# A change to a kernel

A Trainium2 kernel in raw Bass. Each change is traced through the code before it is run; then its result is given, and at the end why.

## The inputs

The reference program's inputs, by name, type and shape:

~~~text
x: float32 [8, 112, 256]
ctx_1024: float32 [8, 375, 256]
g_xattn: float32 [2]
g_ffn: float32 [2]
L0_xattn_Wq: float32 [256, 256]
L0_xattn_Wkv: float32 [256, 512]
L0_xattn_Wp: float32 [256, 256]
L0_xattn_bp: float32 [256]
L0_xattn_ln_g: float32 [16]
L0_xattn_ln_b: float32 [16]
L0_ffn_weight: float32 [256, 256]
L0_ffn_aux_weight1: float32 [256, 256]
L0_ffn_aux_weight2: float32 [256, 256]
L0_ffn_bias: float32 [256]
L1_xattn_Wq1: float32 [256, 512]
L1_xattn_Wk1: float32 [256, 512]
L1_xattn_Wv1: float32 [256, 512]
L1_xattn_Wk2: float32 [256, 512]
L1_xattn_Wv2: float32 [256, 512]
L1_xattn_Wo: float32 [512, 256]
L1_xattn_bo: float32 [256]
L1_ffn_gate_w: float32 [8, 256]
L1_ffn_gate_up_proj: float32 [8, 2048, 256]
L1_ffn_down_proj: float32 [8, 256, 1024]
~~~

## The kernel

This version passes the check below. Parts that the changes do not touch are left out, as marked.

~~~python
import numpy as np
import concourse.bass as bass
from concourse import mybir
from contextlib import ExitStack
F = mybir.dt.float32
FR = mybir.dt.float32r
I32 = mybir.dt.int32
U32 = mybir.dt.uint32
ALU = mybir.AluOpType
ACT = mybir.ActivationFunctionType
AX = mybir.AxisListType
NB, NQ, NC, D = 8, 112, 375, 256
H0, H1 = 16, 8
NT = NB * NQ
NE, NI = 8, 1024
KT1 = [(0, 112), (112, 125), (237, 125), (362, 125)]
KT0 = [(0, 125), (125, 125), (250, 125)]
EPS = 1e-5
class Queue:
    def __init__(self, sem):
        self.sem, self.n, self.items, self.guard = sem, 0, [], []
    def put(self, make, *waits):
        self.n += 1
        self.items.append((make, flat(waits), (self.sem, 1)))
        return (self.sem, self.n)
    def dma(self, count, make, *waits):
        count.n += 16
        self.items.append((make, flat(waits), (count.sem, 16)))
        return (count.sem, count.n)
    def control(self, make):
        self.items.append((make, None, None))
    def issue(self, eng):
        seen = [{}]
        for make, waits, inc in self.items:
            if waits is None:
                make(eng, seen)
                continue
            for sem, value in waits:
                if seen[-1].get(sem.name, 0) < value:
                    eng.wait_ge(sem, value)
                    seen[-1][sem.name] = value
            make(eng).then_inc(*inc)
def f_(ap):
    return ap.bitcast(F)
def matmul3(e, out, a, b, start, stop):
    (ah, al), (bh, bl) = a, b
    e.matmul(out, ah, bh, start=start, stop=False)
    e.matmul(out, ah, bl, start=False, stop=False)
    return e.matmul(out, al, bh, start=False, stop=stop)
class Count:
    def __init__(self, sem):
        self.sem, self.n = sem, 0
def flat(x):
    if x is None:
        return []
    if isinstance(x, list) or (isinstance(x, tuple) and not (len(x) == 2 and isinstance(x[1], int))):
        return [t for y in x for t in flat(y)]
    return [x]
class Ring:
    def __init__(self, slots):
        self.slots, self.idle, self.free = list(slots), list(range(len(slots))), [[] for _ in slots]
    def take(self):
        k = self.idle.pop(0)
        return self.slots[k], self.free[k], k
    def release(self, k, *tokens):
        self.free[k] = flat(tokens)
        self.idle.append(k)
def build(nc, A, out):
    ctx = ExitStack()
    with ctx:
        def sb(name, shape, dt=F):
            return ctx.enter_context(nc.sbuf_tensor(name, shape, dt))
        def sem(name):
            return ctx.enter_context(nc.semaphore(name))
        def overlay(size, *groups):
            made = {}
            for group in groups:
                with ExitStack() as own:
                    for name, n, dt in group:
                        made[name] = own.enter_context(nc.sbuf_tensor(name, [128, n], dt))
            sb(groups[0][0][0] + "_all", [128, size])
            return made
        pe, act, dve, pool, sp = (Queue(sem(n)) for n in ("s_pe", "s_act", "s_dve", "s_pool", "s_sp"))
        ps = ctx.enter_context(nc.psum_tensor("ps", [128, 8, 512], F))
        ident = sb("ident", [128, 128])
        X = sb("X", [NQ, NB, D])
        XN = sb("XN", [NQ, NB, D])
        st = sb("st", [NQ, NB, 6])
        mv = sb("mv", [NQ, NB, 2])
        ve = sb("ve", [NQ, NB])
        rstd = sb("rstd", [NQ, NB])
        mhalf = sb("mhalf", [128, 48])
# ... lines 93 to 95 left out
        B = overlay(30720,
# ... lines 97 to 104 left out
        def tile(name, *shape):
            a = B[name][0:shape[0], :]
            if len(shape) == 3:
                a = a.rearrange("p (a b) -> p a b", a=shape[1])
            if len(shape) == 4:
                a = a.rearrange("p (a b c) -> p a b c", a=shape[1], b=shape[2])
            return a
        CT, ZT = tile("CT", 128, 2, 3000), tile("ZT", 128, 1024)
        QM = [tile(f"QM{i}", 128, H0, NQ) for i in range(2)]
# ... lines 114 to 116 left out
        KK = [tile(f"KK{i}", 128, 8, 488) for i in range(2)]
        QL = [tile(f"QL{i}", 128, 2, 8, NQ) for i in range(2)]
        VV = [tile(f"VV{i}", 125, 4, 512) for i in range(2)]
        W1 = {n: tile(n, 128, 2, 512) for n in w1n}
        WO = tile("WO", 128, 4, 256)
        WR, WL = [B[f"WR{i}"] for i in range(3)], [B[f"WL{i}"] for i in range(3)]
        WH = [B[f"WH{i}"] for i in range(2)]
        WS, XGf = overlay(3584, [("WS", 3584, F)], [("XGf", 2048, FR)]).values()
        XTf, XTo = overlay(1792, [("XT", 1792, F)], [("XTo", 1536, FR)]).values()
        XT = XTf[:, :].rearrange("p (a b) -> p a b", a=2)
        def cols(o, a, b):
            return WS[:, o:o + a * b].rearrange("p (a b) -> p a b", a=a)
        Wq0, Wkv, Wp = cols(0, 2, 256), cols(512, 2, 512), cols(1536, 2, 256)
        FW = [cols(2048 + 512 * i, 2, 256) for i in range(3)]
        GW = sb("GW", [128, 2, NE])
# ... lines 132 to 134 left out
        PF = sb("P", [128, 1536])
        P = PF[0:NQ, :].rearrange("p (a b) -> p a b", a=3)
        PT = sb("PT", [128, 8, 448])
# ... lines 138 to 147 left out
        def load(q, make, *waits):
            nsem[0] += 1
            return q.dma(Count(sem(f"s_in{nsem[0]}")), make, *waits)
        l_x = load(sp, lambda e: e.dma_start(X[:, :, :], A["x"].rearrange("b p d -> p b d")))
        l_wq = load(sp, lambda e: e.dma_start(Wq0[:, :, :], A["L0_xattn_Wq"].rearrange("(k p) n -> p k n", p=128)))
# ... lines 153 to 170 left out
        xs = nc.dram_tensor("xs", [NE * NT, D], F).ap()
        ys = nc.dram_tensor("ys", [NE * NT, D], F).ap()
# ... lines 173 to 175 left out
        def zero_fill(*waits):
            for dst in (xs, ys):
                dz = dst.rearrange("(p r) d -> p (r d)", p=128)
                for i in range(14):
                    t = sp.dma(n_z, lambda e, i=i, dz=dz: e.dma_start(dz[:, i * 1024:(i + 1) * 1024], ZT), c_z, waits)
            zeroed.append(t)
# ... lines 182 to 187 left out
        c = dve.put(lambda e: e.tensor_copy(mk[:, 0:1], mi[:, 1:2]), c)
        c = dve.put(lambda e: e.tensor_scalar(mk[:, 1:2], mk[:, 0:1], 1.0 / 16, None, ALU.mult), c)
        c_mk = dve.put(lambda e: e.tensor_scalar(mk[:, 0:1], mk[:, 1:2], -1.0, 1.0, ALU.mult, ALU.add), c)
        c_tb = dve.put(lambda e: e.memset(ps[:, 2:4, :], 0.0))
        c_v1, c_kp = [], []
        for i in range(2):
            c = pool.put(lambda e, i=i: e.memset(V0[i], 0.0))
            v0h = V0[i].rearrange("p b (h d) -> p (b h) d", d=32)
            c_v1.append(pool.put(lambda e, v0h=v0h: e.memset(v0h[:, :, 16:17], 1.0), c))
            c_kp.append(dve.put(lambda e, i=i: e.tensor_copy(K0[i][:, :, 375:376], ZT[:, 0:8].unsqueeze(2)), c_z))
        c_tg = act.put(lambda e: e.activation(tg[:, :], gt[:, :], ACT.Tanh), l_gx, l_gf)
        c_g4 = dve.put(lambda e: e.tensor_scalar(G4, G, 4.0, None, ALU.mult), l_gb)
        c_b4 = dve.put(lambda e: e.tensor_scalar(B4, Bt, 4.0, None, ALU.mult), l_gb2)
        def center(W, load_tok):
            toks = []
            for k in range(2):
                w = W[:, k, 0:256].rearrange("p (h d) -> p h d", d=16)
                s, u = S2[:, 0:16], S2[:, 16:32]
                a = dve.put(lambda e, w=w, s=s: e.tensor_reduce(s, w, AX.X, ALU.add), load_tok, toks)
                b = dve.put(lambda e, s=s, u=u: e.tensor_scalar(u, s, 1.0 / 16, None, ALU.mult), a, toks)
                c = dve.put(lambda e, w=w, u=u: e.tensor_tensor(
                    w, w, u.unsqueeze(2).to_broadcast([128, 16, 16]), ALU.subtract), b)
                toks = [c]
            return toks
# ... lines 212 to 216 left out
        def later(fn):
            pending.append(fn)
        def run_pending():
            now, pending[:] = pending[:], []
            for fn in now:
                fn()
        def norm_stats(b, *waits):
            a = dve.put(lambda e: e.bn_stats(st[:, b, :], X[:, b, :]), waits)
            a = dve.put(lambda e: e.bn_aggr(mv[:, b, :], st[:, b, :]), a, waits)
            a = pool.put(lambda e: e.tensor_scalar(ve[:, b:b + 1], mv[:, b, 1:2], EPS, None, ALU.add), a)
            rsw[b] = pool.put(lambda e: e.tensor_tensor(rstd[:, b:b + 1], ve[:, b:b + 1], mhalf[0:NQ, 0:1], ALU.pow),
                              a, c_mh)
        def norm_apply(b):
            xnw[b] = dve.put(lambda e: e.tensor_scalar(XN[:, b, :], X[:, b, :], mv[:, b, 0:1], rstd[:, b:b + 1],
                                                       ALU.subtract, ALU.mult), rsw[b], xnr.get(b))
        def transposed(b):
            bk, fr, r = misc.take()
            for k in range(2):
                t = pe.put(lambda e, k=k: e.transpose(ps[:, bk, k * NQ:(k + 1) * NQ],
                                                      XN[:, b, k * 128:(k + 1) * 128], ident[0:NQ, 0:NQ]),
                           xnw[b], fr, c_id)
            xnr[b] = t
            def copied():
                c = act.put(lambda e: e.activation(XT[:, :, b * NQ:(b + 1) * NQ],
                                                   ps[:, bk, 0:2 * NQ].rearrange("p (k n) -> p k n", k=2), ACT.Copy),
                            t, xtr.get(b))
                misc.release(r, c)
                xtw[b] = c
            later(copied)
# ... lines 246 to 248 left out
        def head_norm(get, n, g, be_, store):
            st_ = {}
            def products():
                bk, r, t = get()
                k, kfr, rk = knq.take()
                i, fr, ri = sqq.take()
                def squares():
                    a = act.put(lambda e: e.activation(sq[0:n, i, :], ps[0:n, bk, 0:256], ACT.Square), t, fr)
                    c = act.put(lambda e: e.activation(kn[0:n, k, :], ps[0:n, bk, 0:256], ACT.Copy), t, kfr)
                    misc.release(r, a, c)
                    def stats():
                        b = dve.put(lambda e: e.tensor_reduce(
                            ss[0:n, i, :], sq[0:n, i, :].rearrange("p (h d) -> p h d", d=16), AX.X, ALU.add), a, fr)
                        d = pool.put(lambda e: e.tensor_scalar(sv[0:n, i, :], ss[0:n, i, :], 1.0 / 16, EPS,
                                                               ALU.mult, ALU.add), b, fr)
                        d = pool.put(lambda e: e.tensor_tensor(sr[0:n, i, :], sv[0:n, i, :], mhalf[0:n, 0:16],
                                                               ALU.pow), d, c_mh)
                        st_["sq"] = (i, ri, k, rk, b, c, d)
                    later(stats)
                later(squares)
            def scaled():
                i, ri, k, rk, b, c, d = st_["sq"]
                v = kn[0:n, k, :].rearrange("p (h d) -> p h d", d=16)
                a = dve.put(lambda e: e.tensor_tensor(
                    v, v, sr[0:n, i, :].unsqueeze(2).to_broadcast([n, 16, 16]), ALU.mult), c, d)
                sqq.release(ri, a, b)
                a = pool.put(lambda e: e.tensor_tensor(kn[0:n, k, :], kn[0:n, k, :], g[0:n, :], ALU.mult),
                             a, l_gb, c_g4)
                a = pool.put(lambda e: e.tensor_tensor(kn[0:n, k, :], kn[0:n, k, :], be_[0:n, :], ALU.add),
                             a, l_gb2, c_b4)
                st_["kn"] = (k, rk, a)
            def parts():
                k, rk, a = st_["kn"]
                s, hfr, rs = hlq.take()
                x = kn[0:n, k, :].rearrange("p (g d) -> p g d", d=32).unsqueeze(2).to_broadcast([n, 8, 2, 32])
                if g is G:
                    o = KHL[0:n, s, :, :].rearrange("p g (r v d) -> p g r v d", r=2, v=2)
                    hi, lo = o[:, :, :, 0, :], o[:, :, :, 1, :]
                else:
                    o = KHL[0:n, s, :, :].rearrange("p g (v r d) -> p g v r d", r=2, v=2)
                    hi, lo = o[:, :, 0, :, :], o[:, :, 1, :, :]
                a = act.put(lambda e: e.activation(hi.bitcast(FR), x, ACT.Copy), a, hfr)
                def low():
                    c = dve.put(lambda e: e.tensor_tensor(lo, x, hi, ALU.subtract), a, hfr)
                    knq.release(rk, a, c)
                    store([a, c], s, rs)
                later(lambda: later(low))
            return products, scaled, parts
        events = {}
        def at(step, fn):
            events.setdefault(step, []).append(fn)
        def kv_plan(b):
            buf = b % 2
            qk[b], vv[b] = [], []
            lct = l_ct[0 if b < 1 else 1]
            hl = {}
            def key_products(j):
                off = b * NC + j * 125
                bk, fr, r = misc.take()
                for k in range(2):
                    t = pe.put(lambda e, k=k: e.matmul(ps[0:125, bk, 0:256], CT[:, k, off:off + 125],
                                                       Wkv[:, k, 0:256], start=(k == 0), stop=(k == 1)),
                               lct, w_kv, fr)
                return bk, r, t
            def query_products():
                bk, fr, r = misc.take()
                for k in range(2):
                    t = pe.put(lambda e, k=k: e.matmul(ps[0:NQ, bk, 0:256], XT[:, k, b * NQ:(b + 1) * NQ],
                                                       Wq0[:, k, :], start=(k == 0), stop=(k == 1)),
                               xtw[b], w_q, fr)
                xtr[b] = t
                return bk, r, t
            def values(j):
                off = b * NC + j * 125
                bk, fr, r = misc.take()
                for k in range(2):
                    t = pe.put(lambda e, k=k: e.matmul(ps[0:125, bk, 0:256], CT[:, k, off:off + 125],
                                                       Wkv[:, k, 256:512], start=(k == 0), stop=(k == 1)),
                               lct, w_kv, fr)
                def copied():
                    v = act.put(lambda e: e.activation(
                        V0[buf][:, j, :].rearrange("p (h d) -> p h d", d=32)[:, :, 0:16],
                        ps[0:125, bk, 0:256].rearrange("p (h d) -> p h d", d=16), ACT.Copy),
                        t, c_v1, vfree[b - 2] if b > 1 else None)
                    misc.release(r, v)
                    vv[b].append(v)
                later(copied)
            def spread(j, c):
                tok, s, rs = hl[j]
                m = NQ if j is None else 125
                bk, fr, r = misc.take()
                for g in range(4):
                    t = pe.put(lambda e, g=g: e.transpose(ps[:, bk, g * m:(g + 1) * m], KHL[0:m, s, 4 * c + g, :],
                                                          ident[0:m, 0:m]), tok, fr)
                if c:
                    hlq.release(rs, t)
                src = ps[:, bk, 0:4 * m].rearrange("p (g n) -> p g n", g=4)
                free_ = sfree.get(b - 2)
                def copied():
                    if j is None:
                        qv = QM[buf].rearrange("p (g w) n -> p g w n", w=2)
                        w = [act.put(lambda e: e.activation(qv[:, 4 * c:4 * c + 4, 0, :], src, ACT.Copy,
                                                            scale=mk[:, 0:1]), t, c_mk, free_)]
                        def second():
                            w.append(dve.put(lambda e: e.tensor_scalar(
                                qv[:, 4 * c:4 * c + 4, 1, :], src, mk[:, 1:2], None, ALU.mult), t, c_mk, w, free_))
                            misc.release(r, w)
                            qk[b].extend(w)
                        later(second)
                        return
                    o = K0[buf][:, 4 * c:4 * c + 4, j * 125:(j + 1) * 125]
                    if c == 0:
                        w = act.put(lambda e: e.activation(o, src, ACT.Copy), t, free_)
                    else:
                        w = dve.put(lambda e: e.tensor_copy(o, src), t, free_)
                    misc.release(r, w)
                    qk[b].append(w)
                later(copied)
            base = H0 * (b - 1)
            for j, when in ((0, -8), (1, -4), (None, 0), (2, 4)):
                get = query_products if j is None else (lambda j=j: key_products(j))
                n, g, be_ = (NQ, G4, B4) if j is None else (125, G, Bt)
                steps = head_norm(get, n, g, be_, lambda tok, s, rs, j=j: hl.update({j: (tok, s, rs)}))
                for fn, d in zip(steps, (0, 5, 7)):
                    at(base + when + d, fn)
                for c in range(2):
                    at(base + when + 10 + c, lambda j=j, c=c: spread(j, c))
            at(base - 4, lambda: norm_stats(b, l_x))
            at(base - 3, lambda: norm_apply(b))
            at(base - 2, lambda: transposed(b))
            for j, when in enumerate((5, 8, 13)):
                at(base + when, lambda j=j: values(j))
        def kv1_gen(b, over):
            n, buf = NB + b, b % 2
            kf = [sfree[n - 2], over]
            qk[n], vv[n] = [], []
            xb = XT[:, :, b * NQ:(b + 1) * NQ]
            if b < 2:
                qk[n].append(dve.put(lambda e: e.tensor_copy(KK[buf][:, :, 487:488], mhalf[:, 0:8].unsqueeze(2)),
                                     kf, c_mh))
            for f in range(4):
                bk, fr, r = misc.take()
                for k in range(2):
                    t = pe.put(lambda e, k=k, f=f, bk=bk: e.matmul(
                        ps[:, bk, NQ:487], W1["Wk2"][:, k, f * 128:(f + 1) * 128], CT[:, k, b * NC:(b + 1) * NC],
                        start=(k == 0), stop=(k == 1)), fr, l_w1["Wk2"], l_ct)
                for k in range(2):
                    t = pe.put(lambda e, k=k, f=f, bk=bk: e.matmul(
                        ps[:, bk, 0:NQ], W1["Wk1"][:, k, f * 128:(f + 1) * 128], xb[:, k, :],
                        start=(k == 0), stop=(k == 1)), fr, l_w1["Wk1"], xtw[b])
                def copied(f=f, bk=bk, r=r, t=t):
                    half_ = [(slice(64 * i, 64 * i + 64), slice(64 - 64 * i, 128 - 64 * i)) for i in range(2)]
                    a = [act.put(lambda e, i=i, hi=hi: e.activation(
                        KK[buf][hi, 2 * f + i, 0:487], ps[hi, bk, 0:487], ACT.Copy), t, kf)
                        for i, (hi, lo) in enumerate(half_)]
                    c = [dve.put(lambda e, i=i, hi=hi, lo=lo: e.tensor_tensor(
                        KK[buf][lo, 2 * f + i, 0:487], ps[hi, bk, 0:487], f_(KK[buf][hi, 2 * f + i, 0:487]),
                        ALU.subtract), a[i], kf) for i, (hi, lo) in enumerate(half_)]
                    qk[n].extend(a + c)
                    misc.release(r, c)
# ... lines 409 to 411 left out
            for f in range(4):
                for k in range(2):
                    t = pe.put(lambda e, k=k, f=f, bk=bk: e.matmul(
                        ps[:, bk, f * NQ:(f + 1) * NQ], W1["Wq1"][:, k, f * 128:(f + 1) * 128], xb[:, k, :],
                        start=(k == 0), stop=(k == 1)), fr, l_w1["Wq1"], xtw[b])
            qf = [kf, vfree[n - 2]] if b == 0 else kf
            def q_copied(bk=bk, r=r, t=t):
                for i in range(2):
# ... lines 420 to 432 left out
            yield
            vf = [vfree[n - 2], over, zeroed]
            for j in range(4):
                bk, fr, r = misc.take()
                rows = NQ if j == 0 else 125
                for k in range(2):
                    if j == 0:
# ... lines 440 to 442 left out
                        xtr[b] = t
                    else:
                        off = b * NC + (j - 1) * 125
                        t = pe.put(lambda e, k=k, bk=bk, off=off: e.matmul(
                            ps[0:125, bk, :], CT[:, k, off:off + 125], W1["Wv2"][:, k, :],
                            start=(k == 0), stop=(k == 1)), fr, l_w1["Wv2"], l_ct)
                def v_copied(j=j, bk=bk, r=r, t=t, rows=rows):
                    c = act.put(lambda e: e.activation(VV[buf][0:rows, j, :], ps[0:rows, bk, :], ACT.Copy), t, vf)
                    misc.release(r, c)
                    vv[n].append(c)
                later(v_copied)
                yield
        SR, TR = Ring([0, 1]), Ring([2, 3])
        PR, PTR = Ring([0, 1, 2]), Ring(range(8))
        MR = Ring([0, 1, 2])
# ... lines 458 to 460 left out
        HA = S2[:, 2048:2496].rearrange("p (i c n) -> p i c n", i=2, c=2)
        HB = S2[:, 2496:2944].rearrange("p (i c n) -> p i c n", i=2, c=2)
        def shape_of(n):
            return (0, n, H0, KT0, 4, NC) if n < NB else (1, n - NB, H1, KT1, 2, NQ + NC)
        def stage_s(n, h):
            layer, b, heads, kts, group, nk = shape_of(n)
            buf = b % 2
            bk, fr, r = SR.take()
            if layer == 0:
                t = pe.put(lambda e: e.matmul(ps[0:NQ, bk, 0:376], QM[buf][:, h, :], K0[buf][:, h // 2, :],
                                              start=True, stop=True), fr, qk[n], c_kp)
            else:
                for v in range(2):
                    t = pe.put(lambda e, v=v: e.matmul(ps[0:NQ, bk, 0:488], QL[buf][:, v, h, :], KK[buf][:, h, :],
# ... lines 475 to 481 left out
            if layer == 0:
                a = act.put(lambda e: e.activation(P[:, p, 0:nk], ps[0:NQ, bk, 0:nk], ACT.Exp,
                                                   bias=nm[:, m:m + 1]), a, pfr)
            else:
                a = act.put(lambda e: e.activation(P[:, p, 0:nk], ps[0:NQ, bk, 0:nk], ACT.Exp,
                                                   bias=nm[:, m:m + 1], accum_out=rsum[:, buf, h:h + 1]),
# ... lines 488 to 491 left out
        def stage_t(n, h):
            layer, _, _, kts = shape_of(n)[:4]
            a, p, pr = info[("p", n, h)]
            bk, fr, r = TR.take()
            for j, (o, w) in enumerate(kts):
                t = pe.put(lambda e, j=j, o=o, w=w: e.transpose(
                    ps[0:w, bk, j * NQ:(j + 1) * NQ], P[:, p, o:o + w], ident[0:NQ, 0:NQ]), a, fr, c_tb)
# ... lines 499 to 501 left out
            if h % 2 == 0 or (layer == 0 and h % 4 != 1):
                c = act.put(lambda e: e.activation(PT[0:125, s, 0:w], ps[0:125, bk, 0:w], ACT.Copy), t, pfr)
            else:
                c = dve.put(lambda e: e.tensor_copy(PT[0:125, s, 0:w], ps[0:125, bk, 0:w]), t, pfr)
            TR.release(r, c)
            info[("t", n, h)] = (c, s, sr_)
        def stage_v(n, h0):
            layer, b, heads, kts, group, nk = shape_of(n)
            buf = b % 2
            if layer == 0:
                for j, (o, w) in enumerate(kts):
                    for i in range(group):
                        h = h0 + i
                        c, s, sr_ = info[("t", n, h)]
                        t = pe.put(lambda e, j=j, i=i, s=s, h=h: e.matmul(
                            ps[32 * i:32 * i + 32, 4, (h // 4) * NQ:(h // 4) * NQ + NQ],
                            V0[buf][:, j, h * 32:h * 32 + 32], PT[0:125, s, j * NQ:(j + 1) * NQ],
                            start=(j == 0), stop=(j == 2), tile_position=(0, 32 * i)), c, obfree[0], vv[n])
            else:
                for i in range(group):
                    h = h0 + i
                    c, s, sr_ = info[("t", n, h)]
                    for j, (o, w) in enumerate(kts):
                        t = pe.put(lambda e, j=j, s=s, h=h, w=w: e.matmul(
                            ps[0:NQ, 4, h * 64:(h + 1) * 64], PT[0:w, s, j * NQ:(j + 1) * NQ],
# ... lines 527 to 530 left out
            if h0 + group == heads:
                vfree[n] = t
                return tail_gen(n, t)
            return None
        def residual(b, bk, bi, gi, t, r, tanh=False):
            i = b % 2
# ... lines 537 to 539 left out
            def added(a=a):
                a = dve.put(lambda e: e.scalar_tensor_tensor(X[:, b, :], tt[:, i, :], tg[0:NQ, gi:gi + 1],
                                                             X[:, b, :], ALU.mult, ALU.add), a, c_tg, xnw[b])
                ttf[i] = a
                norm_stats(b, a)
            def tanhed():
                c = act.put(lambda e: e.activation(tt[:, i, :], tt[:, i, :], ACT.Tanh), a)
                later(lambda: added(c))
            if tanh:
                later(tanhed)
            else:
                added()
        def tail_gen(n, t):
# ... lines 553 to 599 left out
            yield
            for _ in range(2 if layer == 0 else 0):
                yield
            norm_apply(b)
            yield
            transposed(b)
# ... lines 606 to 613 left out
            for stage, dst, free_ in ((0, HA[:, i], haf), (1, HB[:, i], hbf)):
# ... lines 615 to 624 left out
                if stage == 0:
                    xtr[b] = t
                else:
                    haf[i] = t
                cur, src = c, dst
# ... lines 630 to 639 left out
            yield
            for _ in range(2 if layer == 0 else 0):
                yield
            norm_apply(b)
            yield
            transposed(b)
        R = {n: sb("r_" + n, [NQ, NB, NE]) for n in ("p", "e1", "o1", "e2", "o2", "p2", "m", "t", "u")}
        r1 = {n: sb("q_" + n, [NQ, NB]) for n in ("mx", "z", "v1", "v2", "a", "b", "w1", "w2", "s1", "s2", "d")}
        i1, i2 = sb("i1", [NQ, NB], U32), sb("i2", [NQ, NB], U32)
        cnt = sb("cnt", [NQ, NE], I32)
        dec = sb("dec", [NQ, NE])
        ebase = sb("ebase", [NQ, NE])
        base_ = sb("base", [NQ, 2, NE])
        ebi = sb("ebi", [NQ, 2, NE], I32)
        tri, ones = sq[0:NQ, 0, 0:NQ], sq[0:NQ, 1, 0:NQ]
        n_sc = Count(sem("s_scatter"))
        con, base_tok, scattered, w_toks = {}, [None], [None], []
        V = lambda f, *w: dve.put(f, *w)
        def router_constants():
            c1 = pool.put(lambda e: e.iota(ebi[:, 0, :], pattern=[[NT, NE]], base=0, channel_multiplier=0))
            c2 = pool.put(lambda e: e.iota(ebi[:, 1, :], pattern=[[-1, NE]], base=NE, channel_multiplier=0))
            c1 = pool.put(lambda e: e.tensor_copy(ebase[:, :], ebi[:, 0, :]), c1)
            con["dec"] = pool.put(lambda e: e.tensor_copy(dec[:, :], ebi[:, 1, :]), c2)
            base_tok[0] = pool.put(lambda e: e.tensor_copy(base_[:, 0, :], ebase[:, :]), c1)
            con["ones"] = c3 = pool.put(lambda e: e.memset(ones[:, :], 1.0), qk[NB - 1])
            con["tri"] = pool.put(lambda e: e.affine_select(out=tri[:, :], in_=ones[:, :], compare_op=ALU.is_ge,
                                                            fill=0.0, base=-1, pattern=[[1, NQ]],
                                                            channel_multiplier=-1), c3)
        def route(b):
# ... lines 669 to 675 left out
            a = V(lambda e: e.tensor_reduce(q["mx"], ps[0:NQ, bk, 0:8], AX.X, ALU.max), t)
            a = V(lambda e: e.tensor_scalar(r["t"], ps[0:NQ, bk, 0:8], q["mx"], None, ALU.subtract), a)
            misc.release(rr, a)
            a = act.put(lambda e: e.activation(r["u"], r["t"], ACT.Exp), a)
            yield
            a = V(lambda e: e.tensor_reduce(q["z"], r["u"], AX.X, ALU.add), a)
            a = V(lambda e: e.reciprocal(q["d"], q["z"]), a)
            a = V(lambda e: e.tensor_scalar(r["p"], r["u"], q["d"], None, ALU.mult), a)
            def first_of(src, v, eq, mx, oh, a):
                a = V(lambda e: e.tensor_reduce(v, src, AX.X, ALU.max), a)
                a = V(lambda e: e.scalar_tensor_tensor(eq, src, v, dec[:, :], ALU.is_equal, ALU.mult), a, con["dec"])
                a = V(lambda e: e.tensor_reduce(mx, eq, AX.X, ALU.max), a)
                return V(lambda e: e.tensor_scalar(oh, eq, mx, None, ALU.is_equal), a)
            a = first_of(r["p"], q["v1"], r["e1"], q["a"], r["o1"], a)
            a = V(lambda e: e.scalar_tensor_tensor(r["p2"], r["o1"], -2.0, r["p"], ALU.mult, ALU.add), a)
# ... lines 691 to 716 left out
            for i_, tok in zip((i1, i2), slots):
                scattered[0] = pool.dma(n_sc, lambda e, i_=i_: e.indirect_dma_start(
                    xs, bass.IndirectOffsetOnAxis(ap=i_[:, b:b + 1], axis=0), XN[:, b, :], None),
                    tok, xnw[b], zeroed)
        lag_t, lag_v = 2, 4
        items = [(n, h) for n in range(2 * NB) for h in range(shape_of(n)[2])]
        first = {n: items.index((n, 0)) for n in range(2 * NB)}
        for b in range(NB):
            kv_plan(b)
        at(first[1] + 1, lambda: zero_fill(qk[1]))
        for b in range(NB):
            g, base = [None], first[NB + b - 1]
            def begin(b=b, g=g):
                g[0] = kv1_gen(b, qk[NB - 1] if b < 2 else [])
            def more(g=g):
                next(g[0], None)
            whens = (0, 2, 4, 5, 7, 9, 10, 12, 14) if b == 0 else (0, 1, 2, 3, 4, 4, 5, 6, 7)
            at(base + whens[0], begin)
            for w in whens:
                at(base + w, more)
        at(first[NB] + 1, router_constants)
        pre_free = []
        at(first[2 * NB - 1], lambda: pre_free.append((pe.sem, pe.n)))
        tails = []
        for s in range(min(events), len(items) + lag_v + 1):
# ... lines 742 to 746 left out
            if 0 <= s - lag_v < len(items):
                n2, h2 = items[s - lag_v]
                group = shape_of(n2)[4]
                if h2 % group == group - 1:
                    g = stage_v(n2, h2 - group + 1)
                    if g is not None:
                        next(g)
                        tails.append(g)
            for g in list(tails):
                if next(g, 0) == 0:
                    tails.remove(g)
            for fn in events.get(s, ()):
                fn()
        big_free = [vfree[2 * NB - 1]]
        wfree_ = {i: pre_free if i < 5 else big_free for i in range(6)}
        while tails or pending:
            run_pending()
            for g in list(tails):
                if next(g, 0) == 0:
                    tails.remove(g)
        big_free = [(pe.sem, pe.n)]
        wfree_[5] = big_free
        xt3 = list(xtw.values())
        ln3 = list(xnw.values())
        w_sem = [Count(sem(f"s_wg{i}")) for i in range(9)]
        wraw, wl = {}, {}
        wread = {}
        def load_expert(e_):
            i = e_ % 3
            for c, (o, n, src) in enumerate(((0, 2048, A["gupT"][e_, :, 0:2048]), (2048, 2048, A["gupT"][e_, :, 2048:4096]),
                                             (4096, 2048, A["dwnT"][e_]))):
                wraw[(e_, c)] = sp.dma(w_sem[3 * i + c], lambda e, o=o, n=n, src=src: e.dma_start(WR[i][:, o:o + n], src),
                                       wfree_[min(3 * e_ + c, 5)] if e_ < 2 else big_free, wread.get(e_ - 3))
        def split_piece(e_, c, first_=False):
            cs = slice(c * 1024, (c + 1) * 1024)
            w, l, h = WR[e_ % 3][:, cs], WL[e_ % 3][:, cs], WH[e_ % 2][:, cs]
            a = act.put(lambda e: e.activation(h, w, ACT.Copy), wraw[(e_, c // 2)], wread.get(e_ - 2))
            q = pool if c % 2 and not first_ else dve
            b = q.put(lambda e: e.tensor_tensor(l, w, f_(h), ALU.subtract), a)
            wl.setdefault(e_, {})[c] = b
        load_expert(0)
        load_expert(1)
        load_expert(2)
        n_tok = V(lambda e: e.tensor_tensor(cnt[:, :], base_[:, 0, :], ebase[:, :], ALU.subtract), base_tok[0])
        sct = scattered[0]
        n_xg = [Count(sem(f"s_xg{i}")) for i in range(5)]
        n_y = [Count(sem(f"s_y{i}")) for i in range(4)]
        begun = [(dve.sem, dve.n), (act.sem, act.n)]
        PTf = PT[:, :, :].rearrange("p a b -> p (a b)")
        HS = PTf[:, 0:1024]
        SG, H32 = (PTf[:, o:o + 1024].rearrange("p (a b) -> p a b", a=2) for o in (1024, 2048))
        HT = HTf[:, 0:3072].rearrange("p (j v n) -> p j v n", j=3, v=2)
        HTo = (HTf[:, 3072:4096], XTo[:, 0:1024])
        XGT = XGf[:, :].rearrange("p (j v n) -> p j v n", j=2, v=2)
        XGTo = XTo[:, 1024:1536].rearrange("p (v n) -> p v n", v=2)
        YS = cols(2048, 4, 256)
        XG = PF[:, 0:1280].rearrange("p (a b) -> p a b", a=5)
        pairs, slots_h = Ring([(0, 1), (2, 3), (4, 7)]), Ring([0, 1, 2])
        halves = Ring([0, 1])
        ybank = [list(begun), list(begun)]
        for ring in (pairs, slots_h, halves):
            ring.free = [list(begun) for _ in ring.free]
        xgfree, xtf, ysf, tl, unit = {}, {}, {}, {}, {}
        def tile_load(row, xi):
            return sp.dma(n_xg[xi], lambda e: e.dma_start(XG[:, xi, :], xs[row:row + 128, :]),
                          sct, xgfree.get(xi), big_free)
        def load_pair(e_):
            tl[e_] = [tile_load(e_ * NT + t_ * 128, 2 * (e_ % 2) + t_) for t_ in range(2)]
        def x_in(e_):
            j = e_ % 2
            (bk, _), fr, r = pairs.take()
            for t_ in range(2):
                for k in range(2):
                    t = pe.put(lambda e, k=k, t_=t_: e.transpose(
                        ps[:, bk, k * 256 + t_ * 128:k * 256 + t_ * 128 + 128],
                        XG[:, 2 * j + t_, k * 128:(k + 1) * 128], ident[:, :]), tl[e_], fr)
                xgfree[2 * j + t_] = t
            a = act.put(lambda e: e.activation(XGT[:, j, 0, :], ps[:, bk, :], ACT.Copy), t, xtf.get(j), begun)
            c = dve.put(lambda e: e.tensor_tensor(XGT[:, j, 1, :], ps[:, bk, :], f_(XGT[:, j, 0, :]), ALU.subtract),
                        a, xtf.get(j))
            pairs.release(r, c)
            tl[("x", e_)] = [a, c]
        def up(e_, dc):
            j = e_ % 2
            banks, fr, r = pairs.take()
            for part_ in range(2):
                for c2 in range(2):
                    for k in range(2):
                        o = k * 2048 + part_ * 1024 + (2 * dc + c2) * 128
                        t = pe.put(lambda e, k=k, o=o, part_=part_, c2=c2: matmul3(
                            e, ps[:, banks[part_], c2 * 256:(c2 + 1) * 256],
                            [WH[e_ % 2][:, o:o + 128], WL[e_ % 3][:, o:o + 128]],
                            [XGT[:, j, v, k * 256:(k + 1) * 256] for v in range(2)], k == 0, k == 1),
                            tl[("x", e_)], fr, wl[e_][o // 1024])
                if part_ == 0:
                    tgate = t
            if dc == 3:
                xtf[j] = t
            i, hfr, rh = halves.take()
            s_ = act.put(lambda e: e.activation(SG[:, i, :], ps[:, banks[0], :], ACT.Silu), tgate, hfr)
            m = dve.put(lambda e: e.tensor_tensor(H32[:, i, :], SG[:, i, :], ps[:, banks[1], :], ALU.mult),
                        s_, t, hfr)
            pairs.release(r, s_, m)
            unit[(e_, dc)] = (i, rh, m)
        def up_split(e_, dc):
            i, rh, m = unit[(e_, dc)]
            s_, fr, r = slots_h.take()
            a = act.put(lambda e: e.activation(HT[:, s_, 0, :], H32[:, i, :], ACT.Copy), m, fr)
            c = dve.put(lambda e: e.tensor_tensor(HT[:, s_, 1, :], H32[:, i, :], f_(HT[:, s_, 0, :]), ALU.subtract),
                        a, fr)
            halves.release(rh, a, c)
            unit[(e_, dc)] = (s_, r, [a, c])
        def down(e_, dc):
            s_, r, toks = unit[(e_, dc)]
            last = []
            for t_ in range(2):
                for c2 in range(2):
                    o, w = c2 * 256 + t_ * 128, 4096 + (2 * dc + c2) * 256
                    t = pe.put(lambda e, t_=t_, c2=c2, o=o, w=w: matmul3(
                        e, ps[:, 5 + t_, 0:256], [HT[:, s_, v, o:o + 128] for v in range(2)],
                        [WH[e_ % 2][:, w:w + 256], WL[e_ % 3][:, w:w + 256]],
                        dc == 0 and c2 == 0, dc == 3 and c2 == 1), toks, ybank[t_], wl[e_][4 + dc // 2])
                last.append(t)
            slots_h.release(r, t)
            if dc == 3:
                for t_ in range(2):
                    y_out(last[t_], 5 + t_, 2 * (e_ % 2) + t_, e_ * NT + t_ * 128)
        def y_out(t, bk, i, row):
            if i % 2:
                c = act.put(lambda e: e.activation(YS[:, i, :], ps[:, bk, 0:256], ACT.Copy), t, ysf.get(i))
            else:
                c = dve.put(lambda e: e.tensor_copy(YS[:, i, :], ps[:, bk, 0:256]), t, ysf.get(i))
            ybank[bk - 5] = [c]
            ysf[i] = sp.dma(n_y[i], lambda e: e.dma_start(ys[row:row + 128, :], YS[:, i, :]), c)
        def extra_tile(e_, t_):
            row = e_ * NT + t_ * 128
            l = tile_load(row, 4)
            for k in range(2):
                t = pe.put(lambda e, k=k: e.transpose(ps[:, 5, k * 128:(k + 1) * 128],
                                                      XG[:, 4, k * 128:(k + 1) * 128], ident[:, :]), l, ybank[0],
                           (act.sem, act.n), (dve.sem, dve.n))
            xgfree[4] = t
            a = act.put(lambda e: e.activation(XGTo[:, 0, :], ps[:, 5, 0:256], ACT.Copy), t)
            c = dve.put(lambda e: e.tensor_tensor(XGTo[:, 1, :], ps[:, 5, 0:256], f_(XGTo[:, 0, :]), ALU.subtract), a)
            hs = []
            for q in range(2):
                for part_ in range(2):
                    bk = 2 * q + part_
                    for k in range(2):
                        o = k * 2048 + part_ * 1024 + q * 512
                        t = pe.put(lambda e, k=k, o=o, bk=bk: matmul3(
                            e, ps[:, bk, :], [XGTo[:, v, k * 128:(k + 1) * 128] for v in range(2)],
                            [WH[e_ % 2][:, o:o + 512], WL[e_ % 3][:, o:o + 512]], k == 0, k == 1), c, a)
                s_ = act.put(lambda e, q=q: e.activation(SG[:, q, :], ps[:, 2 * q, :], ACT.Silu), t)
                hs.append(dve.put(lambda e, q=q: e.tensor_tensor(
                    HS[:, q * 512:(q + 1) * 512], SG[:, q, :], ps[:, 2 * q + 1, :], ALU.mult), s_, t))
            cs = []
            for q, bk in ((0, 4), (1, 7)):
                for k in range(4):
                    kk = 4 * q + k
                    t = pe.put(lambda e, kk=kk, k=k, bk=bk: e.transpose(
                        ps[:, bk, k * 128:(k + 1) * 128], HS[:, kk * 128:(kk + 1) * 128], ident[:, :]), hs[q])
                o = slice(q * 512, (q + 1) * 512)
                a = act.put(lambda e, o=o, bk=bk: e.activation(HTo[0][:, o], ps[:, bk, :], ACT.Copy), t)
                c = dve.put(lambda e, o=o, bk=bk: e.tensor_tensor(HTo[1][:, o], ps[:, bk, :], f_(HTo[0][:, o]),
                                                                  ALU.subtract), a)
                cs.append([a, c])
            for k in range(8):
                t = pe.put(lambda e, k=k: matmul3(
                    e, ps[:, 6, 0:256], [HTo[v][:, k * 128:(k + 1) * 128] for v in range(2)],
                    [WH[e_ % 2][:, 4096 + k * 256:4352 + k * 256], WL[e_ % 3][:, 4096 + k * 256:4352 + k * 256]],
                    k == 0, k == 7), cs[k // 4], ybank[1])
            y_out(t, 6, 2 * (e_ % 2) + 1, row)
        engines = (pe, act, dve, sp)
        def skip_unless(count_above, e_, body):
            counts = [c for c in n_xg + n_y]
            before = [(q, q.n) for q in engines] + [(c, c.n) for c in counts]
            for q in engines:
                def begin(eng, seen, q=q):
                    if seen[-1].get(n_tok[0].name, 0) < n_tok[1]:
                        eng.wait_ge(*n_tok)
                        seen[-1][n_tok[0].name] = n_tok[1]
                    v = eng.value_load(cnt[0:1, e_:e_ + 1], min_val=0, max_val=NT)
                    g = ExitStack()
                    g.enter_context(eng.If(v > count_above))
                    q.guard.append(g)
                    seen.append(dict(seen[-1]))
# ... lines 934 to 936 left out
            for q in engines:
                own = [(q, dict_n(before, q), q.n)]
                if q is sp:
                    own += [d for d in delta if d[0] in counts]
                def end(eng, seen, q=q, own=own):
                    q.guard.pop().close()
                    seen.pop()
                    with eng.Else():
                        for c, a_, b_ in own:
                            if b_ > a_:
                                eng.wait_ge(c.sem, a_)
                                eng.sem_inc(c.sem, b_ - a_)
                q.control(end)
        def dict_n(before, q):
            return [n for c, n in before if c is q][0]
        def overflow(e_, t_):
            def body():
                extra_tile(e_, t_)
                if t_ < 6:
                    overflow(e_, t_ + 1)
            skip_unless(128 * t_, e_, body)
        def all_over():
            toks = [(q.sem, q.n) for q in (pe, act, dve)]
            for ring in (pairs, slots_h, halves):
                for f in ring.free:
                    f += toks
            for k in (0, 1):
                ybank[k] = ybank[k] + toks
        load_pair(0)
        load_pair(1)
        for c in range(6):
            split_piece(0, c, True)
        x_in(0)
        units = [(e_, dc) for e_ in range(NE) for dc in range(4)]
        for i in range(len(units) + 2):
            if i < len(units):
                e_, dc = units[i]
                up(e_, dc)
                if dc == 2 and e_ + 1 < NE:
                    x_in(e_ + 1)
                    if e_ + 2 < NE:
                        load_pair(e_ + 2)
            if 1 <= i <= len(units):
                up_split(*units[i - 1])
            if i >= 2:
                p_, pdc = units[i - 2]
                down(p_, pdc)
                if pdc == 3:
                    overflow(p_, 2)
                    all_over()
                    wread[p_] = (pe.sem, pe.n)
                    if p_ + 3 < NE:
                        load_expert(p_ + 3)
            if i < len(units) and dc >= 1 and e_ + 1 < NE:
                split_piece(e_ + 1, 2 * dc - 2)
                split_piece(e_ + 1, 2 * dc - 1)
        ylast = list(ysf.values())
        n_g = [Count(sem(f"s_g{i}")) for i in range(4)]
        n_o = Count(sem("s_out"))
        yfree = {}
        ot = None
        Y2 = XT.rearrange('p a b -> p (a b)')[:, 0:1024].rearrange('p (a b) -> p a b', a=4)
        OUT = X
        for b in range(NB):
            g = []
            for c_, i_ in enumerate((i1, i2)):
                s_ = (2 * b + c_) % 4
                g.append(pool.dma(n_g[s_], lambda e, b=b, s_=s_, i_=i_: e.indirect_dma_start(
                    Y2[0:NQ, s_, :], None, ys, bass.IndirectOffsetOnAxis(ap=i_[:, b:b + 1], axis=0)),
                    ylast, yfree.get(s_)))
            s0, s1 = (2 * b) % 4, (2 * b + 1) % 4
            i = b % 2
            a = V(lambda e, b=b, i=i, s0=s0: e.tensor_scalar(tt[:, i, :], Y2[0:NQ, s0, :], r1["w1"][:, b:b + 1], None,
                                                             ALU.mult), g[0], w_toks, yfree.get("t%d" % i),
                  ttf[i])
            a = V(lambda e, b=b, i=i, s1=s1: e.scalar_tensor_tensor(
                tt[:, i, :], Y2[0:NQ, s1, :], r1["w2"][:, b:b + 1], tt[:, i, :], ALU.mult, ALU.add), a, g[1])
            yfree[s0] = yfree[s1] = a
# ... lines 1015 to 1021 left out
        block.sync(lambda e: sp.issue(e))
        block.gpsimd(lambda e: pool.issue(e))
        block.scalar(lambda e: act.issue(e))
        block.vector(lambda e: dve.issue(e))
        block.tensor(lambda e: pe.issue(e))
def kernel(**inputs):
    import concourse.bacc as _bacc
    from concourse.bass_utils import run_bass_kernel_spmd as _run
    a = {k: np.asarray(v) for k, v in inputs.items()}
    host = {n: a[n] for n in a if n not in ("ctx_1024", "L0_xattn_ln_g", "L0_xattn_ln_b", "L1_ffn_gate_w",
                                            "L1_ffn_gate_up_proj", "L1_ffn_down_proj")}
    host["ctxT"] = a["ctx_1024"].reshape(NB * NC, D).T
    host["lng16"] = np.tile(a["L0_xattn_ln_g"], 16)
    host["lnb16"] = np.tile(a["L0_xattn_ln_b"], 16)
    host["gate_wT"] = a["L1_ffn_gate_w"].T
    host["gupT"] = a["L1_ffn_gate_up_proj"].reshape(NE, 2 * NI, 2, 128).transpose(0, 3, 2, 1).reshape(NE, 128, 4096)
    host["dwnT"] = a["L1_ffn_down_proj"].reshape(NE, D, 8, 128).transpose(0, 3, 2, 1).reshape(NE, 128, 2048)
    nc = _bacc.Bacc("TRN2", target_bir_lowering=False, num_devices=1)
    arrays, args = {}, {}
    for name, v in host.items():
        v = np.ascontiguousarray(v)
        arrays[f"in_{name}"] = v
        args[name] = nc.dram_tensor(f"in_{name}", v.shape, mybir.dt.from_np(v.dtype), kind="ExternalInput").ap()
    out = nc.dram_tensor("out_0", (NB, NQ, D), F, kind="ExternalOutput").ap()
# ... lines 1046 to 1049 left out
~~~

## The check

Each version is built for the chip and then run in the instruction-level simulator with its race detector on. The run must end, and the outputs must be finite and agree with the reference within bounds. A version can fail by a data race, a semaphore race, a deadlock, NaN or inf, wrong values, a read of memory that it has not written, or a refusal by the build. The simulator fills memory that was never written with NaN and refuses most reads of bytes that still belong to an earlier tile.

## Change 1, to the kernel above

~~~diff
--- before.py
+++ after.py
@@ -365,7 +365,7 @@
                     qk[b].append(w)
                 later(copied)
             base = H0 * (b - 1)
-            for j, when in ((0, -8), (1, -4), (None, 0), (2, 4)):
+            for j, when in ((0, -9), (1, -5), (None, -1), (2, 3)):
                 get = query_products if j is None else (lambda j=j: key_products(j))
                 n, g, be_ = (NQ, G4, B4) if j is None else (125, G, Bt)
                 steps = head_norm(get, n, g, be_, lambda tok, s, rs, j=j: hl.update({j: (tok, s, rs)}))
@@ -373,10 +373,10 @@
                     at(base + when + d, fn)
                 for c in range(2):
                     at(base + when + 10 + c, lambda j=j, c=c: spread(j, c))
-            at(base - 4, lambda: norm_stats(b, l_x))
-            at(base - 3, lambda: norm_apply(b))
-            at(base - 2, lambda: transposed(b))
-            for j, when in enumerate((5, 8, 13)):
+            at(base - 6, lambda: norm_stats(b, l_x))
+            at(base - 4, lambda: norm_apply(b))
+            at(base - 3, lambda: transposed(b))
+            for j, when in enumerate((4,7,12)):
                 at(base + when, lambda j=j: values(j))
         def kv1_gen(b, over):
             n, buf = NB + b, b % 2
@@ -771,10 +771,12 @@
         w_sem = [Count(sem(f"s_wg{i}")) for i in range(9)]
         wraw, wl = {}, {}
         wread = {}
-        def load_expert(e_):
+        def load_expert(e_, chunks=(0, 1, 2)):
             i = e_ % 3
             for c, (o, n, src) in enumerate(((0, 2048, A["gupT"][e_, :, 0:2048]), (2048, 2048, A["gupT"][e_, :, 2048:4096]),
                                              (4096, 2048, A["dwnT"][e_]))):
+                if c not in chunks:
+                    continue
                 wraw[(e_, c)] = sp.dma(w_sem[3 * i + c], lambda e, o=o, n=n, src=src: e.dma_start(WR[i][:, o:o + n], src),
                                        wfree_[min(3 * e_ + c, 5)] if e_ < 2 else big_free, wread.get(e_ - 3))
         def split_piece(e_, c, first_=False):
@@ -785,8 +787,7 @@
             b = q.put(lambda e: e.tensor_tensor(l, w, f_(h), ALU.subtract), a)
             wl.setdefault(e_, {})[c] = b
         load_expert(0)
-        load_expert(1)
-        load_expert(2)
+        load_expert(1, (0, 1))
         n_tok = V(lambda e: e.tensor_tensor(cnt[:, :], base_[:, 0, :], ebase[:, :], ALU.subtract), base_tok[0])
         sct = scattered[0]
         n_xg = [Count(sem(f"s_xg{i}")) for i in range(5)]
@@ -826,6 +827,7 @@
                         a, xtf.get(j))
             pairs.release(r, c)
             tl[("x", e_)] = [a, c]
+            tl[("over", e_)] = tile_load(e_ * NT + 256, 4)
         def up(e_, dc):
             j = e_ % 2
             banks, fr, r = pairs.take()
@@ -880,7 +882,7 @@
             ysf[i] = sp.dma(n_y[i], lambda e: e.dma_start(ys[row:row + 128, :], YS[:, i, :]), c)
         def extra_tile(e_, t_):
             row = e_ * NT + t_ * 128
-            l = tile_load(row, 4)
+            l = tl[("over", e_)] if t_ == 2 else tile_load(row, 4)
             for k in range(2):
                 t = pe.put(lambda e, k=k: e.transpose(ps[:, 5, k * 128:(k + 1) * 128],
                                                       XG[:, 4, k * 128:(k + 1) * 128], ident[:, :]), l, ybank[0],
@@ -962,8 +964,11 @@
                     f += toks
             for k in (0, 1):
                 ybank[k] = ybank[k] + toks
+        act.put(lambda e: e.activation(ve[:, 0:1], mhalf[0:NQ, 0:1], ACT.Silu), (pool.sem, pool.n))
         load_pair(0)
         load_pair(1)
+        load_expert(1, (2,))
+        load_expert(2)
         for c in range(6):
             split_piece(0, c, True)
         x_in(0)
~~~

### Trace

1. Hunks in order.
 - `kv_plan` key/query steps move from (-8,-4,0,4) to (-9,-5,-1,3): rings misc, knq, sqq, hlq; buffers kn, sq, KHL, K0, QM.
 - `norm_stats` -4 to -6, `norm_apply` -3 to -4, `transposed` -2 to -3, `values` (5,8,13) to (4,7,12): st, mv, ve, rstd, XN, XT, V0.
 - `load_expert` gains `chunks`; expert 1's chunk 2 and all of expert 2 are issued after the two `load_pair` calls: WR, `w_sem`.
 - `x_in` gains `tl[("over", e_)] = tile_load(e_ * NT + 256, 4)`: XG[:,4,:], `n_xg[4]`, SP queue.
 - `extra_tile` uses that token when `t_ == 2`.
 - A new ACT Silu writes ve[:,0:1] and reads mhalf, after `(pool.sem, pool.n)`.

2. Schedule shift. Take b=2, base=16. Keys 0 are multiplied at 7, the query at 15, keys 2 at 19. `transposed(2)` is at 13 and queues `copied`, which sets `xtw[2]`; the query products read `xtw[2]` at 15. The gap was two steps and is still two. Where `run_pending` sits in the main loop is left out, but the gap is unchanged. `norm_stats` at 10 sets `rsw[2]` directly, before `norm_apply` at 12.

3. Are `sfree` and `vfree` set before use? The last S item of n=0 is item 15 at step 15, so `sfree[0]` should date from there (its assignment line is left out). The first spread of b=2 is at -9+10+16 = 17, later than 15. For values, V item 15 is handled at step 15+4 = 19, which sets `vfree[0]`; `values(0)` runs at 20 and its copy later. Both reads come after the settings.

4. Does the consumer see complete lists? Item (2,0) is at step 32. The last spread is at 16+3+11 = 30 and its pending copy follows, one step earlier than before. `zero_fill(qk[1])` at 17 and `kv1_gen` at 112 likewise get lists filled no later than before. Whether misc can run empty against tails and `kv1_gen` cannot be formed, as its size and part of those generators are left out. No failure is shown here.

5. Weight loads. The SP order becomes expert 0 chunks 0–2, expert 1 chunks 0–1, load_pair(0), load_pair(1), expert 1 chunk 2, then expert 2. Each keeps its own token in `wraw`; expert 1's first split comes at unit i=1, after all these `load_expert` calls, so every key exists. The pair loads wait for `sct`, whose scatters wait for `zeroed` and tokens that are put earlier; nothing in them waits for a weight load behind the pairs. No cycle appears. WR slots 0, 1 and 2 are distinct, and the waits are `wfree_`/`big_free` as before.

6. The Silu. ve is [112,8], mhalf[0:112,0:1] is F32 in SBUF, so the operands match. Could a pool reader of ve still be running? The wait is on the last pool put, `pool.n`, which follows all `norm_stats` operations. The pool pow also waited on `c_mh`, so mhalf is written. No printed later line reads ve. This is ordered.

7. Now XG[:,4,:]. `x_in(0)` runs before the unit loop and issues rows 256..383 into slot 4, with `n_xg[4]` reaching 16. Its waits are `sct`, `xgfree.get(4)` and `big_free`; `xgfree` is empty for key 4, so that wait is absent.
 At i=2, e_=0, dc=2: `x_in(e_ + 1)` is `x_in(1)`. It issues `tile_load(1152, 4)`, `n_xg[4]` to 32, again with `xgfree.get(4)`.

8. Has anything set `xgfree[4]` by then? The only writer is `xgfree[4] = t` in `extra_tile`. `overflow(0, 2)` is called when `pdc == 3` for p_=0, i-2 = 3, thus i=5. At i=2 the key is still missing, so load 1152 carries no wait for the PE transposes of expert 0's extra tile, nor for load 256.

9. Could other SP items between the two loads order them? Between `x_in(0)` and `x_in(1)`, units 0, 1 and 2 add `up`, `up_split`, `down(0,0)` (which comes after `x_in(1)` anyway) and `split_piece`. None of these puts on sp; `y_out` needs dc=3, and `load_pair(2)` follows `x_in(1)`. So over(0) and over(1) stand next to each other on SP. `issue` has already seen `sct` and `big_free`, so the second gets no new `wait_ge` at all. Both write 128 partitions by 1024 bytes at the same XG address. The Trainium skill states that two DMAs through the same engine or queue are not ordered in their writes, and that only waiting for the first one's completion semaphore before issuing the second orders them. No such wait exists.

10. Is this conditional? `x_in` lies outside `skip_unless`, so both DMAs run whatever the token counts are. Two unordered writes to one SBUF range are therefore present on every run.

11. Follow the reader. At i=5, `extra_tile(0,2)` waits for `n_xg[4]` >= 16, while load 1152 may already be in flight or landed. If expert 0 has more than 256 tokens, the PE transposes read slot 4 while expert 1's rows are being written, or after. That is also an unordered read and write, and the data would be expert 1's. The counter has the same weakness: 16 can be reached partly by the second DMA's engines. For a middle expert, e_=3, `x_in(4)` at i=14 precedes `overflow(3,2)` at i=17; its `xgfree[4]` names a transpose of expert 2's extra chain, still not expert 3's reader. At e_=7 there is no following `x_in`, so that last load is not overwritten before its reader.

12. Does the Else path hang? For sp the nested bodies add to `n_xg[4]` from 32 upward; the Else waits for 32 and then increments. Both outer loads supply 32, so that wait completes.

13. Ranking. The unconditional double write of XG[:,4,:] by over(0) and over(1) comes first; the read against the next load, the shared counter and wrong expert rows depend on overflow. The forecast is a data race reported on XG slot 4, with a semaphore race as second possibility.

Verdict before the run: it fails with a data race (chance of passing: 4 in 100).

### Result

The version failed with a data race.

~~~text
RaceCondition: Single-core race (core 0)
WRITE(P) without proper synchronization with prior op WRITE(P) that updates s_xg4 to 16, but this WRITE only waited on s_xg4 >= 0. Both are SDMA packets (numbered per (queue, engine) ring, over the whole run, in the order their producers registered them): prior is packets on HWDGE queue of SP (qSPDynamicHW) engines 0,1,2,3,4,5,6,7,8,9,10,11,12,13,14,15 (#57 on engine 0); current is packets on HWDGE queue of SP (qSPDynamicHW) engines 0,1,2,3,4,5,6,7,8,9,10,11,12,13,14,15 (#58 on engine 0): same ring (engine 0), but no packet from #57 up to (not including) #58 carries DMB or WB, and a bit on the [cut]
Prior Instruction I-123 :  SP DMACopy out=[dt.float32@P_set+1024:[[1536, 128], [1, 256]]] in=[dt.float32@xs_set+65536:[[256, 128], [1, 256]]] queue=qSPDynamicHW mode=Copy oob_is_err=True cce_op=AluOpType.bypass single_packet=False ant_dge_precooked=True  update:S[s_xg4]+=16
Current Instruction I-124 :  SP DMACopy out=[dt.float32@P_set+1024:[[1536, 128], [1, 256]]] in=[dt.float32@xs_set+294912:[[256, 128], [1, 256]]] queue=qSPDynamicHW mode=Copy oob_is_err=True cce_op=AluOpType.bypass single_packet=False ant_dge_precooked=True  update:S[s_xg4]+=16
~~~

## Trying a fix

Steps 7 to 10 found this fault: I-123 and I-124 write P_set+1024, which is XG[:,4,:], from xs rows 256 and 1152. I-124 waited only for `s_xg4` >= 0, not the 16 of I-123; the message is cut. Each load needs the previous count, and a place after the previous expert's overflow readers.

~~~diff
--- before.py
+++ after.py
@@ -811,5 +811,5 @@
         def tile_load(row, xi):
             return sp.dma(n_xg[xi], lambda e: e.dma_start(XG[:, xi, :], xs[row:row + 128, :]),
-                          sct, xgfree.get(xi), big_free)
+                          sct, xgfree.get(xi), big_free, (n_xg[xi].sem, n_xg[xi].n))
         def load_pair(e_):
             tl[e_] = [tile_load(e_ * NT + t_ * 128, 2 * (e_ % 2) + t_) for t_ in range(2)]
@@ -828,5 +828,4 @@
             pairs.release(r, c)
             tl[("x", e_)] = [a, c]
-            tl[("over", e_)] = tile_load(e_ * NT + 256, 4)
         def up(e_, dc):
             j = e_ % 2
@@ -973,4 +972,5 @@
             split_piece(0, c, True)
         x_in(0)
+        tl[("over", 0)] = tile_load(256, 4)
         units = [(e_, dc) for e_ in range(NE) for dc in range(4)]
         for i in range(len(units) + 2):
@@ -993,4 +993,6 @@
                     if p_ + 3 < NE:
                         load_expert(p_ + 3)
+                    if p_ + 1 < NE:
+                        tl[("over", p_ + 1)] = tile_load((p_ + 1) * NT + 256, 4)
             if i < len(units) and dc >= 1 and e_ + 1 < NE:
                 split_piece(e_ + 1, 2 * dc - 2)
~~~

Each slot-4 load now waits for the whole earlier count and, being issued after the previous overflow, for its last PE transpose. Skipped branches raise both counts, to 80 per expert on `s_xg4`, so the waits can end. The prefetch still precedes its own overflow by four units. The risk is the left-out `delta` lines, the detector's view of counts raised in an Else, or a second fault in the shifted schedule or the new Silu. Chance of passing: 84 in 100.

The patched version passed the check.

The run confirms that the ordered loads pass with the moved schedule, weight loads and Silu together; no hunk was tested alone, and the patched version was not run on a chip. The patch cures the fault. For slots 0 to 3 the added count wait is redundant, since `xgfree` names transposes that waited for the load. It gives up some prefetch distance: experts 1 to 7 load slot 4 at i=4e+1 instead of i=4e-2.

## Why change 1 failed

The deciding rule is in the Trainium skill's DMA page: two DMAs on one engine or queue are not ordered in their writes; the completion semaphore orders them. Before the change, `extra_tile` itself issued each slot-4 load, its transposes waited for that load, and the next load waited for them through `xgfree[4]`. A chip would be exposed too: expert 0's extra tile could read expert 1's rows when it holds more than 256 tokens (not run).

The trace in hindsight. The forecast was right, by the right cause. Steps 7 to 10 decided it, and they hold.

One sentence of step 11 is false: that expert 7's load is not overwritten before its reader. `x_in(7)` queues that load at i=26; `overflow(6, 2)`, at i=29, nests `extra_tile(6, 3)`, whose `tile_load` writes slot 4 when expert 6 holds more than 384 tokens; and expert 7's reader is built only at i=33. The forecast does not rest on it.

Steps 2 to 4 rested in part on left-out lines (where `run_pending` is called, the `sfree` assignment, the size of `misc` and parts of the generators) and said so. The patched version keeps the shifted schedule, reordered weight loads and Silu, so those doubts close for the simulator. Step 11's reader race and shared `s_xg4` count are not named in the message; the patched version has neither, since each load into slot 4 after the first waits for the full earlier count and, through `xgfree[4]`, for the reader.

To carry over. When a load into a single-slot buffer is prefetched earlier, check at the moment each load is queued whether the slot's free token is already set, and whether the load's waits, or earlier waits of the queue that issues it, cover both the previous load and its reader, conditional readers included.
